# A change to a kernel

A Trainium2 kernel in Tile for eight cores. Each change is traced through the code before it is run; then its result is given, and at the end why.

## The inputs

From the reference program:

~~~python
kernel_name = 'mk_flamingo_gated_d1_seqx_r4_59b707'
~~~

The reference program's inputs, by name, type and shape, before any split over the cores:

~~~text
x: bfloat16 [4, 512, 256]
ctx_1024: bfloat16 [4, 512, 256]
g_xattn: bfloat16 [1]
g_ffn: bfloat16 [1]
L0_xattn_wq: bfloat16 [256, 256]
L0_xattn_bq: bfloat16 [256]
L0_xattn_wk: bfloat16 [256, 256]
L0_xattn_bk: bfloat16 [256]
L0_xattn_wv: bfloat16 [256, 256]
L0_xattn_bv: bfloat16 [256]
L0_ffn_Wq: bfloat16 [256, 256]
L0_ffn_Wk_c: bfloat16 [256, 64]
L0_ffn_Wv_c: bfloat16 [256, 64]
L0_ffn_Wk: bfloat16 [64, 256]
L0_ffn_Wv: bfloat16 [64, 256]
L0_ffn_Wo: bfloat16 [256, 256]
L0_ffn_W_shared_in: bfloat16 [256, 1024]
L0_ffn_W_shared_out: bfloat16 [512, 256]
L0_ffn_W1_shared: bfloat16 [256, 1024]
L0_ffn_W2_experts: bfloat16 [8, 512, 256]
L0_ffn_Wg_gate: bfloat16 [256, 2]
L0_ffn_We_gate: bfloat16 [256, 8]
L0_ffn_group_bias: bfloat16 [2]
L0_ffn_expert_bias: bfloat16 [8]
L0_ffn_norm1_w: bfloat16 [256]
L0_ffn_norm2_w: bfloat16 [256]
~~~

## The kernel

This version passes the check below.

~~~python
import numpy as np
import ml_dtypes
import concourse.bass as bass
import concourse.tile as tile
from concourse.masks import make_identity
from concourse import mybir
from concourse.libnrt import (
    PhysicalAddress,
    get_dma_mask_from_physical,
    logical_to_physical_core_id,
)
from concourse.kernels.custom_comms.operand import DstId, remote_transfer
F32 = mybir.dt.float32
F16 = mybir.dt.float16
BF = mybir.dt.bfloat16
AF = mybir.ActivationFunctionType
OP = mybir.AluOpType
AX = mybir.AxisListType
BATCH = ("core_a", "core_b")
def input_shard_spec():
    return {
        "x": (BATCH, "hbm", None),
        "ctx_1024": (BATCH, None, None),
    }
def _tables():
    ident = np.eye(128)
    mask = np.zeros((128, 4, 128), np.float32)
    for h in range(8):
        mask[h * 16:(h + 1) * 16, h % 4, :] = 1
    p = np.arange(128) % 16
    inv = 1.0 / 10000.0 ** (np.arange(0, 16, 2, dtype=np.float32) / 16)
    ang = np.arange(512, dtype=np.float32)[None, :] * inv[p // 2][:, None].astype(np.float32)
    rope = np.stack([np.cos(ang), np.sin(ang)], 1).reshape(128, 2, 2, 256)
    rope = np.ascontiguousarray(rope.transpose(2, 0, 1, 3)).astype(np.float32)
    return ident, mask, rope
def _engines(mask, n, skip=0):
    es = [e for e in range(16) if mask >> e & 1 and not skip >> e & 1][:n]
    assert len(es) == n
    return sum(1 << e for e in es)
SHIFT1 = 10.0
SHIFT2 = 40.0
SUM_MAX = 1e25
class Kern:
    def __init__(self, tc, ins, outs):
        self.tc, self.nc, self.ins, self.outs = tc, tc.nc, ins, outs
    def load(self):
        nc, ins, cp = self.nc, self.ins, self.cp
        _, mask, rope = _tables()
        t = lambda shape, dt, name: cp.tile(shape, dt, name=name)
        I = lambda k: ins["L0_xattn_" + k]
        Fn = lambda k: ins["L0_ffn_" + k]
        bc = lambda ap, n: ap[:].rearrange("(o n) -> o n", o=1).broadcast_to([128, n])
        rows = lambda ap: ap[:, :].rearrange("(c p) o -> p c o", p=128)
        self.x_bf = t([128, 2, 256], BF, "x_bf")
        nc.sync.dma_start(out=self.x_bf[:], in_=ins["x"][0].rearrange("(c p) d -> p c d", p=128))
        self.wnat = {k: t([128, 2, 256], BF, "n" + k) for k in ("wk", "wq", "wv")}
        nc.scalar.dma_start(out=self.wnat["wk"][:], in_=rows(I("wk")))
        nc.sync.dma_start(out=self.wnat["wq"][:], in_=rows(I("wq")))
        self.ctx = t([128, 4, 256], BF, "ctx")
        nc.sync.dma_start(out=self.ctx[:], in_=ins["ctx_1024"][0].rearrange("(c p) d -> p c d", p=128))
        self.bias = t([128, 3, 256], BF, "bias")
        nc.sync.dma_start(out=self.bias[:, 1, :], in_=bc(I("bk"), 256))
        nc.sync.dma_start(out=self.bias[:, 0, :], in_=bc(I("bq"), 256))
        self.mask = t([128, 4, 128], F16, "mask")
        nc.sync.dma_start(out=self.mask[:], in_=nc.inline_tensor(mask.astype(np.float16), name="hmask")[:])
        nc.sync.dma_start(out=self.wnat["wv"][:], in_=rows(I("wv")))
        nc.sync.dma_start(out=self.bias[:, 2, :], in_=bc(I("bv"), 256))
        self.warm = t([128, 1], F32, "warm")
        nc.vector.memset(self.warm[:], 0.0)
        nc.scalar.activation(self.warm[:], self.warm[:], AF.Exp)
        self.ident = t([128, 128], BF, "ident")
        make_identity(nc, self.ident[:])
        self.identh = t([128, 128], F16, "identh")
        nc.gpsimd.tensor_copy(self.identh[:], self.ident[:])
        self.eps = t([128, 1], F32, "eps")
        nc.vector.memset(self.eps[:], 1e-6)
        self.mhalf = t([128, 2], F32, "mhalf")
        nc.gpsimd.memset(self.mhalf[:], -0.5)
        self.avg = t([128, 1], BF, "avg")
        nc.vector.memset(self.avg[:], 1.0 / 128)
        self.idle = t([128, 512], BF, "idle")
        nc.vector.memset(self.idle[:], 0.0)
        self.keep_warm(6)
        self.one = t([128, 1], BF, "one")
        nc.vector.memset(self.one[:], 1.0)
        self.g = t([128, 2], BF, "g")
        self.tg = t([128, 2], F32, "tg")
    def load_late(self):
        nc, ins, cp = self.nc, self.ins, self.cp
        rope = _tables()[2]
        t = lambda shape, dt, name: cp.tile(shape, dt, name=name)
        Fn = lambda k: ins["L0_ffn_" + k]
        bc = lambda ap, n: ap[:].rearrange("(o n) -> o n", o=1).broadcast_to([128, n])
        rows = lambda ap: ap[:, :].rearrange("(c p) o -> p c o", p=128)
        self.Wc = t([128, 2, 128], BF, "Wc")
        nc.sync.dma_start(out=self.Wc[:, :, 0:64], in_=rows(Fn("Wk_c")))
        nc.sync.dma_start(out=self.Wc[:, :, 64:128], in_=rows(Fn("Wv_c")))
        self.Wkv = t([128, 256], BF, "Wkv")
        nc.sync.dma_start(out=self.Wkv[0:64, :], in_=Fn("Wk")[:, :])
        nc.sync.dma_start(out=self.Wkv[64:128, :], in_=Fn("Wv")[:, :])
        self.Wq = t([128, 2, 256], BF, "Wq")
        nc.sync.dma_start(out=self.Wq[:], in_=rows(Fn("Wq")))
        self.rope = t([128, 2, 256], F32, "rope")
        half = nc.sync.partition_id() % 2
        rt = nc.inline_tensor(rope, name="ropetab")
        nc.sync.dma_start(out=self.rope[:], in_=rt[bass.ds(half, 1)].rearrange("o p a t -> (o p) a t"))
        self.Wo = t([128, 2, 256], BF, "Wo")
        nc.sync.dma_start(out=self.Wo[:], in_=rows(Fn("Wo")))
        nc.gpsimd.dma_start(out=self.g[:, 0:1], in_=bc(ins["g_xattn"], 1))
        nc.gpsimd.dma_start(out=self.g[:, 1:2], in_=bc(ins["g_ffn"], 1))
        self.n1 = t([128, 256], BF, "n1")
        nc.gpsimd.dma_start(out=self.n1[:], in_=bc(Fn("norm1_w"), 256))
        self.n2 = t([128, 256], BF, "n2")
        nc.gpsimd.dma_start(out=self.n2[:], in_=bc(Fn("norm2_w"), 256))
        self.Wg = t([128, 2, 10], BF, "Wg")
        nc.gpsimd.dma_start(out=self.Wg[:, :, 0:2], in_=rows(Fn("Wg_gate")))
        nc.gpsimd.dma_start(out=self.Wg[:, :, 2:10], in_=rows(Fn("We_gate")))
        self.gb = t([128, 10], BF, "gb")
        nc.gpsimd.dma_start(out=self.gb[:, 0:2], in_=bc(Fn("group_bias"), 2))
        nc.gpsimd.dma_start(out=self.gb[:, 2:10], in_=bc(Fn("expert_bias"), 8))
        self.W1 = t([128, 2, 1024], BF, "W1")
        nc.sync.dma_start(out=self.W1[:], in_=rows(Fn("W1_shared")))
        self.Ws = t([128, 2, 1024], BF, "Ws")
        nc.sync.dma_start(out=self.Ws[:], in_=rows(Fn("W_shared_in")))
        self.Wso = t([128, 4, 256], BF, "Wso")
        nc.sync.dma_start(out=self.Wso[:], in_=rows(Fn("W_shared_out")))
        self.W2 = t([128, 8, 4, 256], BF, "W2")
        for j in range(4):
            nc.sync.dma_start(
                out=self.W2[:, 2 * j:2 * j + 2], in_=Fn("W2_experts")[2 * j:2 * j + 2].rearrange("e (c p) d -> p e c d", p=128))
    def evac(self, eng, dst, src, scale=1.0):
        nc = self.nc
        if eng == "act":
            nc.scalar.activation(dst, src, AF.Copy, scale=scale)
        elif scale == 1.0:
            nc.vector.tensor_copy(dst, src)
        else:
            nc.vector.tensor_scalar(dst, src, scale, None, op0=OP.mult)
    def wtile(self, shape, dt, name):
        return self.wp.tile(shape, dt, name=name, tag="w")
    def stile(self, shape, dt, name):
        return self.scp.tile(shape, dt, name=name, tag="s")
    def ftile(self, shape, dt, name):
        return self.fp.tile(shape, dt, name=name, tag="f")
    def otile(self, shape, dt, name):
        return self.op.tile(shape, dt, name=name, tag="o")
    def transpose2(self, dst, src, eng, ps=None):
        nc = self.nc
        if ps is None:
            ps = self.wtile([128, 2, 128], F16, "tps")
        for c in range(2):
            nc.tensor.transpose(ps[:, c, :], src[:, c * 128:(c + 1) * 128], self.identh[:])
        self.evac(eng, dst, ps[:])
    def qblocks(self, dst, qT, grp):
        src = qT.rearrange("p (o t) -> p o t", o=1).broadcast_to([128, 4, 128])
        self.nc.vector.tensor_tensor(dst[:, grp], src, self.mask[:], op=OP.mult)
    def keep_warm(self, n):
        ps = self.wtile([128, 512], F32, "warm_ps")
        for _ in range(n):
            self.nc.tensor.matmul(ps[:], lhsT=self.idle[:, 0:128], rhs=self.idle[:], start=True, stop=True)
    def pad(self, i, n, cols=512):
        if i not in self.score:
            self.score[i] = self.stile([128, 8, 128], F32, "s_ps")
        for _ in range(n):
            self.nc.tensor.matmul(self.score[i][:, 0:cols // 128, :], lhsT=self.idle[:, 0:128], rhs=self.idle[:, 0:cols],
                                  start=True, stop=True)
    def S(self, i, pad=0):
        nc = self.nc
        qblk, grp, kt, _, _, _, shift = self.steps[i]
        self.pad(i, min(pad, 1), pad)
        s = self.score.pop(i)
        for a in range(2):
            r = slice(64 * a, 64 * a + 64)
            nc.tensor.matmul(s[:, 4 * a:4 * a + 4, :], lhsT=kt()[r], rhs=qblk()[r, grp, :, :], start=True, stop=True)
        p = self.pp.tile([128, 8, 128], BF, name="p_sb")
        self.exp = nc.scalar.activation(p[:], s[:], AF.Exp, bias=-shift).ins
        self.probs[i] = p
    def P(self, i):
        nc = self.nc
        _, grp, _, v, o_ps, first, _ = self.steps[i]
        p = self.probs.pop(i)
        for h in range(8):
            nc.tensor.matmul(o_ps()[:, h, :], lhsT=p[:, h, :], rhs=v()[:, grp * 8 + h, :],
                             start=first and h == 0, stop=True, skip_group_check=True)
    def normalized(self, o, o_ps, grp, slot):
        nc = self.nc
        rc = self.rcs[:, slot, grp * 8:grp * 8 + 8].rearrange("p (h o) -> p h o", o=1)
        nc.vector.reciprocal(rc, o_ps[:, :, 16:17])
        nc.vector.tensor_tensor(o.rearrange("p (h e) -> p h e", h=8), o_ps[:, :, 0:16],
                                rc.broadcast_to([128, 8, 16]), op=OP.mult)
    def start(self):
        tc, nc = self.tc, self.nc
        t = lambda shape, dt, name: self.cp.tile(shape, dt, name=name)
        self.rcs = t([128, 4, 16], F32, "rcs")
        st = t([128, 2, 6], F32, "bst")
        mv = t([128, 2, 2], F32, "bmv")
        rs = t([128, 2], F32, "brs")
        for qt in range(2):
            nc.vector.bn_stats(st[:, qt, :], self.x_bf[:, qt, :])
        for qt in range(2):
            nc.vector.bn_aggr(mv[:, qt, :], st[:, qt, :])
        nc.vector.tensor_scalar(rs[:], mv[:, :, 1], 1e-5, None, op0=OP.add)
        self.pow0 = nc.gpsimd.tensor_tensor(rs[:], rs[:], self.mhalf[:], op=OP.pow).ins
        wT = {}
        wT["wk"] = self.wtrans("wk", self.wtile, "dve")
        wT["wq"] = self.wtrans("wq", self.wtile, "act")
        ctxT = [t([128, 2, 256], BF, "ctxT%d" % i) for i in range(2)]
        xn = [t([128, 256], F16, "xn%d" % i) for i in range(2)]
        xnT = [t([128, 2, 128], F16, "xnT%d" % i) for i in range(2)]
        def context(half):
            ps = self.stile([128, 2, 256], BF, "cps")
            for ic in range(2):
                for c in range(2):
                    nc.tensor.transpose(ps[:, ic, c * 128:(c + 1) * 128],
                                        self.ctx[:, 2 * half + c, ic * 128:(ic + 1) * 128], self.ident[:])
            self.evac("act", ctxT[half][:], ps[:])
        for qt in range(2):
            nc.vector.tensor_scalar(xn[qt][:], self.x_bf[:, qt, :], mv[:, qt, 0:1], rs[:, qt:qt + 1],
                                    op0=OP.subtract, op1=OP.mult)
        context(0)
        self.transpose2(xnT[0][:], xn[0][:], "dve", self.otile([128, 2, 128], F16, "xps"))
        bps = self.wtile([128, 4], F32, "bps")
        bcol = t([128, 4], F32, "bcol")
        for j in range(4):
            nc.tensor.matmul(bps[:, j:j + 1], lhsT=self.bias[:, j // 2, (j % 2) * 128:(j % 2 + 1) * 128], rhs=self.avg[:],
                             start=True, stop=True, skip_group_check=True)
        nc.vector.tensor_copy(bcol[:], bps[:])
        context(1)
        kT = [t([128, 512], F16, "kT%d" % g) for g in range(2)]
        qT = [[t([128, 128], F16, "qT%d%d" % (g, i)) for i in range(2)] for g in range(2)]
        self.qblk = [[t([128, 2, 4, 128], F16, "qblk%d%d" % (a, i)) for i in range(2)] for a in range(2)]
        self.kT1 = kT
        self.v1 = [t([128, 16, 17], BF, "v%d" % c) for c in range(4)]
        for c in range(4):
            nc.gpsimd.memset(self.v1[c][:, :, 16:17], 1.0)
        for qt in range(2):
            nc.gpsimd.memset(self.vv[qt][0][:, :, 16:17], 1.0)
        def queries(grp, qt):
            ps = self.wtile([128, 128], F32, "pq")
            for ic in range(2):
                nc.tensor.matmul(ps[:], lhsT=wT["wq"][:, ic, grp * 128:(grp + 1) * 128], rhs=xnT[qt][:, ic, :],
                                 start=(ic == 0), stop=(ic == 1))
            nc.vector.tensor_scalar(qT[grp][qt][:], ps[:], bcol[:, grp:grp + 1], 0.25, op0=OP.add, op1=OP.mult)
            self.qblocks(self.qblk[0][qt], qT[grp][qt][:], grp)
        def keys(grp, half, eng):
            ps = self.wtile([128, 256], F32, "pk")
            for ic in range(2):
                nc.tensor.matmul(ps[:], lhsT=wT["wk"][:, ic, grp * 128:(grp + 1) * 128], rhs=ctxT[half][:, ic, :],
                                 start=(ic == 0), stop=(ic == 1))
            dst, b = kT[grp][:, half * 256:(half + 1) * 256], bcol[:, 2 + grp:3 + grp]
            if eng == "act":
                nc.scalar.activation(dst, ps[:], AF.Identity, bias=b)
            else:
                nc.vector.tensor_scalar(dst, ps[:], b, None, op0=OP.add)
        def values(c):
            ps = (self.wtile if c >= 2 else self.otile)([128, 256], F32, "pv")
            for ic in range(2):
                nc.tensor.matmul(ps[:], lhsT=ctxT[c // 2][:, ic, (c % 2) * 128:(c % 2 + 1) * 128], rhs=wT["wv"][:, ic, :],
                                 start=(ic == 0), stop=(ic == 1))
            nc.vector.tensor_tensor(self.v1[c][:, :, 0:16], ps[:].rearrange("p (h e) -> p h e", h=16),
                                    self.bias[:, 2, :].rearrange("p (h e) -> p h e", h=16), op=OP.add)
        queries(0, 0)
        keys(0, 0, "act")
        keys(0, 1, "dve")
        queries(1, 0)
        self.S(0)
        self.S(1)
        wT["wv"] = self.wtrans("wv", self.otile, "dve")
        keys(1, 0, "dve")
        keys(1, 1, "dve")
        self.S(2)
        values(0)
        values(1)
        values(2)
        self.S(3)
        self.P(0)
        values(3)
        self.S(4)
        self.P(1)
        self.transpose2(xnT[1][:], xn[1][:], "dve")
        queries(0, 1)
        queries(1, 1)
        self.P(2)
    def wtrans(self, k, pool, eng):
        nc = self.nc
        ps = pool([128, 2, 256], BF, "wps")
        for oc in range(2):
            for ic in range(2):
                nc.tensor.transpose(ps[:, ic, oc * 128:(oc + 1) * 128],
                                    self.wnat[k][:, oc, ic * 128:(ic + 1) * 128], self.ident[:])
        w = self.cp.tile([128, 2, 256], BF, name="T" + k)
        self.evac(eng, w[:], ps[:])
        return w
    def compose(self):
        nc = self.nc
        with self.tc.issue_after(self.exp):
            nc.scalar.activation(self.tg[:], self.g[:], AF.Tanh)
        t = lambda shape, dt, name: self.cp.tile(shape, dt, name=name)
        pair = lambda ap: ap.rearrange("p (a two) -> p a two", two=2)
        ps = self.wtile([128, 2, 128], BF, "pwc")
        for ic in range(2):
            nc.tensor.transpose(ps[:, ic, :], self.Wc[:, ic, :], self.ident[:])
        WcT = t([128, 2, 128], BF, "WcT")
        nc.vector.tensor_copy(WcT[:], ps[:])
        yield
        self.Wkr = t([128, 2, 2, 256], F16, "Wkr")
        self.Wvf = t([128, 2, 256], F16, "Wvf")
        for ic in range(2):
            ps = self.wtile([128, 256], F32, "pwk")
            nc.tensor.matmul(ps[:], lhsT=WcT[0:64, ic, :], rhs=self.Wkv[0:64, :], start=True, stop=True)
            nc.vector.tensor_copy(self.Wkr[:, ic, 0, :], ps[:])
            d, s = pair(self.Wkr[:, ic, 1, :]), pair(self.Wkr[:, ic, 0, :])
            nc.gpsimd.tensor_scalar(d[:, :, 0], s[:, :, 1], -1.0, None, op0=OP.mult)
            nc.gpsimd.tensor_copy(d[:, :, 1], s[:, :, 0])
            ps = self.wtile([128, 256], F32, "pwv")
            nc.tensor.matmul(ps[:], lhsT=WcT[64:128, ic, :], rhs=self.Wkv[64:128, :], start=True, stop=True)
            nc.vector.tensor_copy(self.Wvf[:, ic, :], ps[:])
            yield
        self.Wqr = t([128, 2, 2, 256], BF, "Wqr")
        with self.tc.issue_after(self.pow0):
            for ic in range(2):
                nc.gpsimd.tensor_scalar(self.Wqr[:, ic, 0, :], self.Wq[:, ic, :], 0.25, None, op0=OP.mult)
                d, s = pair(self.Wqr[:, ic, 1, :]), pair(self.Wqr[:, ic, 0, :])
                nc.gpsimd.tensor_scalar(d[:, :, 0], s[:, :, 1], -1.0, None, op0=OP.mult)
                nc.gpsimd.tensor_copy(d[:, :, 1], s[:, :, 0])
            self.n2g = t([128, 256], F32, "n2g")
            nc.gpsimd.tensor_scalar(self.n2g[:], self.n2[:], self.tg[:, 1:2], None, op0=OP.mult)
    def middle(self, qt, exchange=True):
        nc, sp = self.nc, self.sp
        ev = "act" if qt else "dve"
        x1 = self.x1[qt]
        st = sp.tile([128, 2, 6], F32, name="cst")
        o = sp.tile([128, 256], F32, name="o_sb")
        for grp in range(2):
            gs = slice(grp * 128, (grp + 1) * 128)
            self.normalized(o[:, gs], self.o1[qt, grp], grp, qt)
            nc.vector.scalar_tensor_tensor(x1[:, gs], o[:, gs], self.tg[:, 0:1], self.x_bf[:, qt, gs], op0=OP.mult, op1=OP.add)
            nc.vector.bn_stats(st[:, grp, :], x1[:, gs])
            if grp == 0:
                yield
        mv = sp.tile([128, 2], F32, name="cmv")
        nc.vector.bn_aggr(mv[:], st[:])
        rs = sp.tile([128, 1], F32, name="crs")
        nc.vector.tensor_scalar(rs[:], mv[:, 1:2], 1e-5, None, op0=OP.add)
        nc.gpsimd.tensor_tensor(rs[:], rs[:], self.mhalf[:, 0:1], op=OP.pow)
        srch = sp.tile([128, 256], F16, name="srch")
        nc.vector.tensor_scalar(srch[:], x1[:], mv[:, 0:1], rs[:], op0=OP.subtract, op1=OP.mult)
        yield
        srcT = sp.tile([128, 2, 128], F16, name="srcT")
        self.transpose2(srcT[:], srch[:], "dve")
        yield
        rt = self.rope[:, :, qt * 128:(qt + 1) * 128]
        kown, vown = self.kk[qt][0], self.vv[qt][0]
        self.rotated(kown[:], self.Wkr, srcT, rt)
        ps = self.wtile([128, 256], F32, "pv2")
        for ic in range(2):
            nc.tensor.matmul(ps[:], lhsT=srcT[:, ic, :], rhs=self.Wvf[:, ic, :], start=(ic == 0), stop=(ic == 1))
        self.evac(ev, vown[:, :, 0:16], ps[:].rearrange("p (h e) -> p h e", h=16))
        if exchange:
            self.send([qt], self.cc.sems[qt])
        yield
        q2T = sp.tile([128, 2, 128], F16, name="q2T")
        self.rotated(q2T[:], self.Wqr, srcT, rt)
        for grp in range(2):
            self.qblocks(self.qblk[1][qt], q2T[:, grp, :], grp)
        nc.gpsimd.tensor_scalar(self.src[qt][:], x1[:], mv[:, 0:1], rs[:], op0=OP.subtract, op1=OP.mult)
    def rotated(self, dst, w, srcT, rt):
        nc = self.nc
        ps = self.wtile([128, 2, 2, 128], F32, "prot")
        for grp in range(2):
            for a in range(2):
                for ic in range(2):
                    nc.tensor.matmul(ps[:, grp, a, :], lhsT=w[:, ic, a, grp * 128:(grp + 1) * 128], rhs=srcT[:, ic, :],
                                     start=(ic == 0), stop=(ic == 1), skip_group_check=True)
        m = self.sp.tile([128, 2, 2, 128], F16, name="rot")
        rt = rt.rearrange("p (o a) t -> p o a t", o=1).broadcast_to([128, 2, 2, 128])
        nc.vector.tensor_tensor(m[:], ps[:], rt, op=OP.mult)
        nc.vector.tensor_tensor(dst, m[:, :, 0, :], m[:, :, 1, :], op=OP.add)
    def arms(self):
        for arm in self.tc.SwitchCoreId([mybir.EngineType.Pool], n=256):
            par = arm.node_id_4 & 1
            phys = [logical_to_physical_core_id(arm.logical - arm.logical % 8 + r, par, trn_type="TRN2") for r in range(8)]
            yield arm, phys, arm.logical % 8
    def send(self, qts, sem):
        cc = self.cc
        for arm, phys, me in self.arms():
            pa = PhysicalAddress.from_phys(phys[me ^ 1])
            mask = get_dma_mask_from_physical(phys[me], phys[me ^ 1])
            to = [DstId(rid=arm.pa.rid, pnc=pa.pnc)]
            m1 = _engines(mask, 8)
            m2 = _engines(mask, 8, m1)
            for qt in qts:
                (kown, koth), (vown, voth) = self.kk[qt], self.vv[qt]
                cc.remote_dma_fused([
                    remote_transfer(dst_ids=to, dma_engine_mask=m1, remote_sem=sem.sem, src=kown[:], dst=koth[:]),
                    remote_transfer(dst_ids=to, dma_engine_mask=m2, remote_sem=sem.sem, src=vown[:], dst=voth[:]),
                ])
        cc.wait_inc(sem, 16 * len(qts), acquire=[a for qt in qts for a in (self.kk[qt][1][:], self.vv[qt][1][:])])
    def rms_scale(self, u, name, eng):
        nc, sp = self.nc, self.sp
        junk = sp.tile([128, 256], BF, name="junk")
        ss = sp.tile([128, 1], F32, name="ss" + name)
        if eng == "act":
            nc.scalar.activation(junk[:], u, AF.Square, scale=1.0 / 16, accum_out=ss[:])
        else:
            nc.vector.scalar_tensor_tensor(junk[:], u, 1.0 / 256, u, op0=OP.mult, op1=OP.mult, accum_out=ss[:])
        rs = sp.tile([128, 1], F32, name="rr" + name)
        nc.vector.tensor_scalar(rs[:], ss[:], 1e-6, None, op0=OP.add)
        nc.gpsimd.tensor_tensor(rs[:], rs[:], self.mhalf[:, 0:1], op=OP.pow)
        return rs
    def hidden(self, w, fT, name, qt):
        nc = self.nc
        tile = self.wtile if self.fp is None else self.ftile
        ps = [tile([128, 4, 128], F32, name + "ab"[a]) for a in range(2)]
        for a in range(2):
            for c in range(4):
                for ic in range(2):
                    nc.tensor.matmul(ps[a][:, c, :], lhsT=w[:, ic, a * 512 + c * 128:a * 512 + (c + 1) * 128],
                                     rhs=fT[:, ic, :], start=(ic == 0), stop=(ic == 1), skip_group_check=True)
        return ps
    def swiglu(self, ps, name, pool):
        nc, sp = self.nc, self.sp
        th = sp.tile([128, 4, 128], F32, name="th")
        self.tanh = nc.scalar.activation(th[:], ps[0][:, :, :], AF.Tanh, scale=0.5).ins
        h = sp.tile([128, 4, 128], BF, name="hT" + name)
        u = sp.tile([128, 4, 128], F32, name="su")
        nc.vector.scalar_tensor_tensor(u[:], th[:], 1.0, ps[0][:, :, :], op0=OP.add, op1=OP.mult)
        if pool:
            bb = sp.tile([128, 4, 128], F32, name="bb")
            nc.scalar.activation(bb[:], ps[1][:, :, :], AF.Copy, scale=0.5)
            nc.gpsimd.tensor_tensor(h[:], u[:], bb[:], op=OP.mult)
        else:
            nc.vector.scalar_tensor_tensor(h[:], u[:], 0.5, ps[1][:, :, :], op0=OP.mult, op1=OP.mult)
        return h
    def gates(self, fT, tile):
        nc, sp = self.nc, self.sp
        ps = tile([128, 10], F32, "pg")
        for ic in range(2):
            nc.tensor.matmul(ps[:], lhsT=fT[:, ic, :], rhs=self.Wg[:, ic, :], start=(ic == 0), stop=(ic == 1))
        lg = sp.tile([128, 10], F32, name="lg")
        nc.vector.tensor_tensor(lg[:], ps[:], self.gb[:], op=OP.add)
        yield
        ng = sp.tile([128, 1], F32, name="ng")
        nc.vector.tensor_reduce(ng[:], lg[:, 0:2], axis=AX.X, op=OP.max, negate=True)
        pen = sp.tile([128, 2], F32, name="pen")
        nc.vector.tensor_scalar(pen[:, 0:1], lg[:, 0:1], lg[:, 1:2], -1e30, op0=OP.is_lt, op1=OP.mult)
        nc.vector.tensor_scalar(pen[:, 1:2], lg[:, 0:1], lg[:, 1:2], -1e30, op0=OP.is_ge, op1=OP.mult)
        eg = sp.tile([128, 2], F32, name="eg")
        sg = sp.tile([128, 1], F32, name="sg")
        nc.scalar.activation(eg[:], lg[:, 0:2], AF.Exp, bias=ng[:], accum_out=sg[:])
        le = sp.tile([128, 2, 4], F32, name="le")
        nc.vector.tensor_tensor(le[:], lg[:, 2:10].rearrange("p (a b) -> p a b", a=2),
                                pen[:].rearrange("p (a o) -> p a o", o=1).broadcast_to([128, 2, 4]), op=OP.add)
        lef = le[:].rearrange("p a b -> p (a b)")
        yield
        m8 = sp.tile([128, 8], F32, name="m8")
        nc.vector.max(m8[:], lef)
        yield
        ne = sp.tile([128, 1], F32, name="ne")
        nc.vector.tensor_scalar(ne[:], m8[:, 0:1], -1.0, None, op0=OP.mult)
        nc.vector.memset(m8[:, 2:8], 3e38)
        ee = sp.tile([128, 8], F32, name="ee")
        se = sp.tile([128, 1], F32, name="se")
        nc.scalar.activation(ee[:], lef, AF.Exp, bias=ne[:], accum_out=se[:])
        rep = sp.tile([128, 8], F32, name="rep")
        nc.vector.match_replace(out=rep[:], in_to_replace=m8[:], in_values=lef, imm_value=3.3e38)
        yield
        den = sp.tile([128, 1], F32, name="den")
        nc.vector.tensor_tensor(den[:], sg[:], se[:], op=OP.mult)
        nc.vector.reciprocal(den[:], den[:])
        keep = sp.tile([128, 8], F32, name="keep")
        nc.vector.scalar_tensor_tensor(keep[:], rep[:], 3.2e38, ee[:], op0=OP.is_ge, op1=OP.mult)
        yield
        w = sp.tile([128, 8], F32, name="wexp")
        nc.vector.tensor_scalar(w[:], keep[:], den[:], None, op0=OP.mult)
        self.wexp = w
    def ffn(self, qt):
        nc, sp = self.nc, self.sp
        ev = "act" if qt else "dve"
        tile = self.wtile
        sa = sp.tile([128, 256], F16, name="sa")
        for grp in range(2):
            self.normalized(sa[:, grp * 128:(grp + 1) * 128], self.o2[qt, grp], grp, 2 + qt)
            yield
        saT = sp.tile([128, 2, 128], F16, name="saT")
        self.transpose2(saT[:], sa[:], ev, tile([128, 2, 128], F16, "tps"))
        yield
        ps = tile([128, 256], F32, "po")
        for ic in range(2):
            nc.tensor.matmul(ps[:], lhsT=saT[:, ic, :], rhs=self.Wo[:, ic, :], start=(ic == 0), stop=(ic == 1))
        u = sp.tile([128, 256], F32, name="u1")
        nc.vector.tensor_tensor(u[:], ps[:], self.src[qt][:], op=OP.add)
        yield
        rs = self.rms_scale(u[:], "a", ev)
        f = sp.tile([128, 256], F16, name="f16")
        nc.vector.scalar_tensor_tensor(f[:], u[:], rs[:], self.n1[:], op0=OP.mult, op1=OP.mult)
        fT = sp.tile([128, 2, 128], F16, name="fT")
        self.transpose2(fT[:], f[:], ev, tile([128, 2, 128], F16, "tps"))
        yield
        for _ in self.gates(fT, tile):
            pass
        w = self.wexp
        h = self.swiglu(self.hidden(self.W1, fT, "h1", qt), "r", False)
        yield
        sh = self.swiglu(self.hidden(self.Ws, fT, "h2", qt), "s", True)
        if qt == 1:
            dm = sp.tile([128, 1], F32, name="dm")
            with self.tc.issue_after(self.tanh):
                nc.scalar.activation(dm[:], self.eps[:], AF.Sqrt)
        yield
        ps = (self.otile if qt else self.wtile)([128, 256], F32, "psh")
        nc.tensor.matmul(ps[:], lhsT=self.identh[:], rhs=f[:], start=True, stop=False)
        acc = sp.tile([128, 256], F32, name="acc")
        first = True
        for b in range(4):
            ep = self.ftile([128, 2, 256], F32, "pe")[:, :, :]
            for c in range(4):
                nc.tensor.matmul(ep, lhsT=h[:, c, :], rhs=self.W2[:, 2 * b:2 * b + 2, c, :], start=(c == 0), stop=(c == 3))
            ys = []
            for j in range(2):
                e = 2 * b + j
                if b % 2 == 0:
                    y = sp.tile([128, 256], F16, name="ye%d" % j)
                    nc.scalar.activation(y[:], ep[:, j, :], AF.Copy, scale=w[:, e:e + 1])
                    ys.append(y)
                elif first:
                    first = False
                    nc.vector.tensor_scalar(acc[:], ep[:, j, :], w[:, e:e + 1], None, op0=OP.mult)
                else:
                    nc.vector.scalar_tensor_tensor(acc[:], ep[:, j, :], w[:, e:e + 1], acc[:], op0=OP.mult, op1=OP.add)
            if b % 2 == 0:
                held = ys
            if b % 2 == 1:
                for y in held:
                    nc.tensor.matmul(ps[:], lhsT=self.identh[:], rhs=y[:], start=False, stop=False)
            yield
        for c in range(4):
            nc.tensor.matmul(ps[:], lhsT=sh[:, c, :], rhs=self.Wso[:, c, :], start=False, stop=(c == 3))
        nc.vector.tensor_tensor(acc[:], ps[:], acc[:], op=OP.add)
        if qt == 0:
            rs = self.rms_scale(acc[:], "b", "dve")
        else:
            ss = sp.tile([128, 1], F32, name="ssb1")
            junk = sp.tile([128, 256], BF, name="junk")
            nc.scalar.activation(junk[:], acc[:], AF.Square, scale=1.0 / 16, accum_out=ss[:])
            sq = sp.tile([128, 1], F32, name="sqb")
            nc.scalar.activation(sq[:], ss[:], AF.Sqrt, bias=self.eps[:])
            rs = sp.tile([128, 1], F32, name="rsb")
            nc.vector.reciprocal(rs[:], sq[:])
        z = sp.tile([128, 256], F32, name="z")
        nc.vector.tensor_tensor(z[:], acc[:], self.n2g[:], op=OP.mult)
        yield
        nc.vector.scalar_tensor_tensor(self.yout[qt][:], z[:], rs[:], self.x1[qt][:], op0=OP.mult, op1=OP.add)
    def gather(self, sems, every, eng):
        tc, nc, cc = self.tc, self.nc, self.cc
        for arm, phys, me in self.arms():
            pa = PhysicalAddress.from_phys(phys[0])
            mask = _engines(get_dma_mask_from_physical(phys[me], phys[0]), 8)
            for qt in range(2):
                cc.remote_dma(every[qt][:, me], self.yout[qt][:], remote_sem=sems[qt], pid=pa.pnc,
                              routing_id=arm.pa.rid, dma_engine_mask=mask)
            if me == 0:
                for qt in range(2):
                    cc.wait_inc(sems[qt], 64, acquire=[every[qt][:]])
        out = self.outs[0][:, :, :].rearrange("a b d -> (a b d)").rearrange("(r c p d) -> c p r d", r=8, c=2, p=128)
        with tc.If(nc.partition_id() == 0):
            for qt in range(2):
                eng.dma_start(out=out[qt], in_=every[qt][:])
    def check_sums(self):
        nc, cc = self.nc, self.cc
        t = lambda shape, dt, name: self.cp.tile(shape, dt, name=name)
        rcs = self.rcs[:].rearrange("p a b -> p (a b)")
        ok = t([128, 64], F32, "ok")
        nc.vector.tensor_scalar(ok[:], rcs, 1.0 / SUM_MAX, None, op0=OP.is_ge)
        both = t([128, 64], F32, "okboth")
        cnt = t([128, 1], F32, "okcnt")
        nc.vector.scalar_tensor_tensor(both[:], rcs, SUM_MAX, ok[:], op0=OP.is_le, op1=OP.mult, accum_out=cnt[:])
        cntb = t([128, 1], BF, "okcntb")
        nc.vector.tensor_copy(cntb[:], cnt[:])
        ps = self.wtile([1, 1], F32, "okps")
        nc.tensor.matmul(ps[:], lhsT=cntb[:], rhs=self.one[:], start=True, stop=True)
        mine = t([1, 16], F32, "okmine")
        nc.vector.tensor_copy(mine[:], ps[:].broadcast_to([1, 16]))
        cc.remote_dma_broadcast_einops(self.okall[:], mine[:], remote_sem=cc.sems[4], repeat="R p f -> S p R f")
    def redo_if_unsafe(self):
        nc, tc, cc = self.nc, self.tc, self.cc
        t = lambda shape, dt, name: self.cp.tile(shape, dt, name=name)
        cc.wait_inc(cc.sems[4], 16, acquire=[self.okall[:]])
        tot = t([1, 1], F32, "oktot")
        nc.vector.tensor_reduce(tot[:], self.okall[:, :, 0], axis=AX.X, op=OP.add)
        bad = t([1, 1], mybir.dt.int32, "bad")
        nc.vector.tensor_scalar(bad[:], tot[:], 8 * 128 * 64 - 0.5, None, op0=OP.is_lt)
        rv = nc.values_load(bad[0:1, 0:1], min_val=0, max_val=1)
        with tc.If(rv > 0):
            self.redo()
    def attend_exact(self, qblk, kts, vts):
        nc, sp = self.nc, self.sp
        o_ps = [self.otile([128, 8, 17], F32, "o_ps") for _ in range(2)]
        for h in range(16):
            s = self.ftile([128, 512], F32, "sx")
            for j, kt in enumerate(kts):
                r = slice(h % 8 // 4 * 64, h % 8 // 4 * 64 + 64)
                nc.tensor.matmul(s[:, j * 128:(j + 1) * 128], lhsT=qblk[r, h // 8, h % 4, :],
                                 rhs=kt[h // 8][r], start=(j == 0), stop=(j == 3), skip_group_check=True)
            mx = sp.tile([128, 1], F32, name="mx")
            nc.vector.tensor_reduce(mx[:], s[:], axis=AX.X, op=OP.max, negate=True)
            p = sp.tile([128, 512], BF, name="px")
            nc.scalar.activation(p[:], s[:], AF.Exp, bias=mx[:])
            pt = self.wtile([128, 4, 128], BF, "ptx")
            for j in range(4):
                nc.tensor.transpose(pt[:, j, :], p[:, j * 128:(j + 1) * 128], self.ident[:])
            ptb = sp.tile([128, 4, 128], BF, name="ptx_sb")
            nc.vector.tensor_copy(ptb[:], pt[:])
            for j in range(4):
                nc.tensor.matmul(o_ps[h // 8][:, h % 8, :], lhsT=ptb[:, j, :], rhs=vts[j][:, h, :],
                                 start=(j == 0), stop=(j == 3), skip_group_check=True)
        return o_ps
    def redo(self):
        cc = self.cc
        chunk = lambda g, c: self.kT1[g][:, c * 128:(c + 1) * 128]
        for qt in range(2):
            self.o1[qt, 0], self.o1[qt, 1] = self.attend_exact(self.qblk[0][qt], [[chunk(g, c) for g in range(2)] for c in range(4)], self.v1)
            for _ in self.middle(qt, False):
                pass
        self.send([0, 1], cc.sems[5])
        kts = [[self.kk[q][o][:, g, :] for g in range(2)] for o in range(2) for q in range(2)]
        vts = [self.vv[q][o] for o in range(2) for q in range(2)]
        for qt in range(2):
            self.o2[qt, 0], self.o2[qt, 1] = self.attend_exact(self.qblk[1][qt], kts, vts)
            for _ in self.ffn(qt):
                pass
        self.gather([cc.sems[6], cc.sems[7]], self.every[2:4], self.nc.gpsimd)
    def run(self):
        nc = self.nc
        t = lambda shape, dt, name: self.cp.tile(shape, dt, name=name)
        self.x1 = [t([128, 256], F32, "x1_%d" % i) for i in range(2)]
        self.src = [t([128, 256], F32, "src%d" % i) for i in range(2)]
        self.o1, self.o2, self.probs, self.score, self.steps = {}, {}, {}, {}, []
        def acc(store, *key):
            def get():
                if key not in store:
                    store[key] = self.otile([128, 8, 17], F32, "o_ps")
                return store[key]
            return get
        for qt in range(2):
            for grp in range(2):
                for c in range(4):
                    self.steps.append((lambda qt=qt: self.qblk[0][qt], grp,
                                       lambda grp=grp, c=c: self.kT1[grp][:, c * 128:(c + 1) * 128],
                                       lambda c=c: self.v1[c], acc(self.o1, qt, grp), c == 0, SHIFT1))
        order = [[(kq, oth, grp) for kq in range(2) for oth in range(2) for grp in range(2)],
                 [(kq, oth, grp) for grp in range(2) for kq in range(2) for oth in range(2)]]
        for qt in range(2):
            for kq, oth, grp in order[qt]:
                self.steps.append((lambda qt=qt: self.qblk[1][qt], grp,
                                   lambda kq=kq, oth=oth, grp=grp: self.kk[kq][oth][:, grp, :],
                                   lambda kq=kq, oth=oth: self.vv[kq][oth], acc(self.o2, qt, grp),
                                   (kq, oth) == (0, 0), SHIFT2))
        self.spool = self.tc.psum_pool(name="sps", bufs=2)
        self.scp = self.spool.__enter__()
        E = mybir.EngineType
        S, P = self.S, self.P
        with self.tc.manual_schedule(engines={E.Activation, E.DVE, E.PE, E.Pool, E.SP}):
            self.load()
            self.start()
            self.load_late()
        with self.tc.manual_schedule(engines={E.PE}):
            m = [self.middle(0), self.middle(1)]
            comp = self.compose()
            f = [self.ffn(0), self.ffn(1)]
            def go(g, n=1):
                for _ in range(n):
                    next(g, None)
            extras = {
                5: [(comp, 1), (m[0], 1)], 6: [(comp, 1)], 7: [(comp, 1)], 8: [(comp, 1)],
                9: [(m[0], 1)], 13: [(m[0], 1), (m[1], 1)], 14: [(m[0], 1)], 15: [(m[0], 1)],
                17: [(m[1], 1)],
                24: [(f[0], 1)], 25: [(f[0], 1)], 26: [(f[0], 1)], 27: [(f[0], 1)], 29: [(f[0], 1), (f[1], 1)],
                30: [(f[0], 1)],
            }
            lean = [5, 8, 10, 11, 12, 16, 17, 18, 22, 23, 24, 25, 26, 27, 28, 29]
            for i in range(5, 32):
                if i == 17:
                    P(15)
                if i != 21:
                    S(i, 384 if i in lean else 0)
                if i not in (17, 20, 21):
                    P(i - 2)
                for g, n in extras.get(i, []):
                    go(g, n)
                if i == 19:
                    P(18)
                    self.pad(20, 3)
                    P(19)
                    go(m[1])
                    self.pad(20, 2)
                    go(m[1])
                    self.pad(20, 1)
                if i == 20:
                    S(21)
                    go(m[1])
            P(30)
            P(31)
            go(f[1])
            self.spool.__exit__(None, None, None)
            with self.tc.psum_pool(name="fps", bufs=4) as self.fp:
                for k, n in [(0, 1), (1, 1), (0, 1), (1, 1), (0, 2), (1, 1), (0, 1), (1, 2), (0, 2), (1, 20)]:
                    go(f[k], n)
                self.check_sums()
                self.gather(self.cc.sems[2:4], self.every[0:2], nc.sync)
        with self.tc.psum_pool(name="xps", bufs=4) as self.fp:
            self.redo_if_unsafe()
def kernel(tc, ins, outs):
    nc = tc.nc
    k = Kern(tc, ins, outs)
    with (
        tc.sbuf_pool(name="const", bufs=1) as k.cp,
        tc.sbuf_pool(name="work", bufs=2) as k.sp,
        tc.sbuf_pool(name="probs", bufs=6) as k.pp,
        tc.psum_pool(name="wps", bufs=2) as k.wp,
        tc.psum_pool(name="ops", bufs=2) as k.op,
    ):
        k.fp = None
        t = lambda shape, dt, name: k.cp.tile(shape, dt, name=name)
        k.kk = [[t([128, 2, 128], F16, "k%d%d" % (i, a)) for a in range(2)] for i in range(2)]
        k.vv = [[t([128, 16, 17], BF, "vv%d%d" % (i, a)) for a in range(2)] for i in range(2)]
        k.every = [t([128, 8, 256], BF, "every%d" % i) for i in range(4)]
        k.yout = [t([128, 256], BF, "yout%d" % i) for i in range(2)]
        k.okall = t([1, 8, 16], F32, "okall")
        shared = [k.okall[:], *[a[:] for a in k.every], *[k.kk[i][1][:] for i in range(2)], *[k.vv[i][1][:] for i in range(2)]]
        with tc.collective(replica_groups=[list(range(8))], shared_outs=shared, sems=8) as k.cc:
            k.run()
~~~

## The check

Each version is built for the chip and then run in the instruction-level simulator with its race detector on. The run must end, and the outputs must be finite and agree with the reference within bounds. A version can fail by a data race, a semaphore race, a deadlock, NaN or inf, wrong values, a read of memory that it has not written, or a refusal by the build. The simulator fills memory that was never written with NaN and refuses most reads of bytes that still belong to an earlier tile. Tile gives a tile its slot at its first write; tiles of one tag take their slots in the order in which the code first writes them, while other ready work may be reordered; a deadlock over slots is found when the kernel is built.

## Change 1, to the kernel above

~~~diff
--- before.py
+++ after.py
@@ -351,7 +351,8 @@
         yield
         rt = self.rope[:, :, qt * 128:(qt + 1) * 128]
         kown, vown = self.kk[qt][0], self.vv[qt][0]
-        self.rotated(kown[:], self.Wkr, srcT, rt)
+        for g, n in [(0, 2)] if qt == 0 else [(0, 1), (1, 1)]:
+            self.rotated(kown, self.Wkr, srcT, rt, g, n)
         ps = self.wtile([128, 256], F32, "pv2")
         for ic in range(2):
             nc.tensor.matmul(ps[:], lhsT=srcT[:, ic, :], rhs=self.Wvf[:, ic, :], start=(ic == 0), stop=(ic == 1))
@@ -360,22 +361,22 @@
             self.send([qt], self.cc.sems[qt])
         yield
         q2T = sp.tile([128, 2, 128], F16, name="q2T")
-        self.rotated(q2T[:], self.Wqr, srcT, rt)
+        self.rotated(q2T, self.Wqr, srcT, rt, 0, 2)
         for grp in range(2):
             self.qblocks(self.qblk[1][qt], q2T[:, grp, :], grp)
         nc.gpsimd.tensor_scalar(self.src[qt][:], x1[:], mv[:, 0:1], rs[:], op0=OP.subtract, op1=OP.mult)
-    def rotated(self, dst, w, srcT, rt):
-        nc = self.nc
-        ps = self.wtile([128, 2, 2, 128], F32, "prot")
-        for grp in range(2):
+    def rotated(self, dst, w, srcT, rt, g0, n):
+        nc = self.nc
+        ps = self.wtile([128, n, 2, 128], F32, "prot")
+        for g in range(n):
             for a in range(2):
                 for ic in range(2):
-                    nc.tensor.matmul(ps[:, grp, a, :], lhsT=w[:, ic, a, grp * 128:(grp + 1) * 128], rhs=srcT[:, ic, :],
+                    nc.tensor.matmul(ps[:, g, a, :], lhsT=w[:, ic, a, (g0 + g) * 128:(g0 + g + 1) * 128], rhs=srcT[:, ic, :],
                                      start=(ic == 0), stop=(ic == 1), skip_group_check=True)
-        m = self.sp.tile([128, 2, 2, 128], F16, name="rot")
-        rt = rt.rearrange("p (o a) t -> p o a t", o=1).broadcast_to([128, 2, 2, 128])
+        m = self.sp.tile([128, n, 2, 128], F16, name="rot%d" % n)
+        rt = rt.rearrange("p (o a) t -> p o a t", o=1).broadcast_to([128, n, 2, 128])
         nc.vector.tensor_tensor(m[:], ps[:], rt, op=OP.mult)
-        nc.vector.tensor_tensor(dst, m[:, :, 0, :], m[:, :, 1, :], op=OP.add)
+        nc.vector.tensor_tensor(dst[:, g0:g0 + n, :], m[:, :, 0, :], m[:, :, 1, :], op=OP.add)
     def arms(self):
         for arm in self.tc.SwitchCoreId([mybir.EngineType.Pool], n=256):
             par = arm.node_id_4 & 1
@@ -427,7 +428,7 @@
         nc.vector.scalar_tensor_tensor(u[:], th[:], 1.0, ps[0][:, :, :], op0=OP.add, op1=OP.mult)
         if pool:
             bb = sp.tile([128, 4, 128], F32, name="bb")
-            nc.scalar.activation(bb[:], ps[1][:, :, :], AF.Copy, scale=0.5)
+            self.half = nc.scalar.activation(bb[:], ps[1][:, :, :], AF.Copy, scale=0.5).ins
             nc.gpsimd.tensor_tensor(h[:], u[:], bb[:], op=OP.mult)
         else:
             nc.vector.scalar_tensor_tensor(h[:], u[:], 0.5, ps[1][:, :, :], op0=OP.mult, op1=OP.mult)
@@ -461,7 +462,7 @@
         nc.vector.memset(m8[:, 2:8], 3e38)
         ee = sp.tile([128, 8], F32, name="ee")
         se = sp.tile([128, 1], F32, name="se")
-        nc.scalar.activation(ee[:], lef, AF.Exp, bias=ne[:], accum_out=se[:])
+        self.gate = nc.scalar.activation(ee[:], lef, AF.Exp, bias=ne[:], accum_out=se[:]).ins
         rep = sp.tile([128, 8], F32, name="rep")
         nc.vector.match_replace(out=rep[:], in_to_replace=m8[:], in_values=lef, imm_value=3.3e38)
         yield
@@ -505,7 +506,7 @@
         sh = self.swiglu(self.hidden(self.Ws, fT, "h2", qt), "s", True)
         if qt == 1:
             dm = sp.tile([128, 1], F32, name="dm")
-            with self.tc.issue_after(self.tanh):
+            with self.tc.issue_after(self.half), self.tc.issue_after(self.gate):
                 nc.scalar.activation(dm[:], self.eps[:], AF.Sqrt)
         yield
         ps = (self.otile if qt else self.wtile)([128, 256], F32, "psh")
@@ -672,19 +673,21 @@
                 for _ in range(n):
                     next(g, None)
             extras = {
-                5: [(comp, 1), (m[0], 1)], 6: [(comp, 1)], 7: [(comp, 1)], 8: [(comp, 1)],
-                9: [(m[0], 1)], 13: [(m[0], 1), (m[1], 1)], 14: [(m[0], 1)], 15: [(m[0], 1)],
-                17: [(m[1], 1)],
+                5: [(comp, 1), (m[0], 1)], 6: [(comp, 1)], 8: [(comp, 1)], 9: [(m[0], 1)], 10: [(comp, 1)],
+                12: [(m[0], 1)], 13: [(m[0], 1)], 14: [(m[0], 1), (m[1], 1)], 17: [(m[1], 1)],
                 24: [(f[0], 1)], 25: [(f[0], 1)], 26: [(f[0], 1)], 27: [(f[0], 1)], 29: [(f[0], 1), (f[1], 1)],
-                30: [(f[0], 1)],
+                31: [(f[0], 1)],
             }
-            lean = [5, 8, 10, 11, 12, 16, 17, 18, 22, 23, 24, 25, 26, 27, 28, 29]
+            pads = {i: 512 for i in [5, 7, 9, 10, 11, 12, 16, 17, 18, 22, 23, 24, 25, 26, 27, 28, 29]}
+            for i in [6, 8, 30]:
+                pads[i] = 256
+            early = [9, 17, 25, 29]
             for i in range(5, 32):
-                if i == 17:
-                    P(15)
+                if i in early:
+                    P(i - 2)
                 if i != 21:
-                    S(i, 384 if i in lean else 0)
-                if i not in (17, 20, 21):
+                    S(i, pads.get(i, 0))
+                if i not in early + [20, 21]:
                     P(i - 2)
                 for g, n in extras.get(i, []):
                     go(g, n)
@@ -695,7 +698,6 @@
                     go(m[1])
                     self.pad(20, 2)
                     go(m[1])
-                    self.pad(20, 1)
                 if i == 20:
                     S(21)
                     go(m[1])
@@ -704,7 +706,7 @@
             go(f[1])
             self.spool.__exit__(None, None, None)
             with self.tc.psum_pool(name="fps", bufs=4) as self.fp:
-                for k, n in [(0, 1), (1, 1), (0, 1), (1, 1), (0, 2), (1, 1), (0, 1), (1, 2), (0, 2), (1, 20)]:
+                for k, n in [(0, 1), (1, 2), (0, 2), (1, 1), (0, 1), (1, 2), (0, 3), (1, 20)]:
                     go(f[k], n)
                 self.check_sums()
                 self.gather(self.cc.sems[2:4], self.every[0:2], nc.sync)
~~~

### Trace

1. Hunks in order.
- `middle`: key projection becomes one call `(0, 2)` for qt 0 and two calls `(0, 1), (1, 1)` for qt 1. It touches `kk[qt][0]`.
- `rotated`: takes `g0, n`; "w" tile `[128, n, 2, 128]`, SBUF tile `rot%d`, destination `dst[:, g0:g0 + n, :]`.
- `swiglu` and `gates`: record `self.half` and `self.gate`.
- `ffn`: the dummy Sqrt sits under two nested `issue_after` blocks.
- `run`: `extras`, pad widths (512 and 256), `early`, one removed `pad(20, 1)`, and a new list for the tail. These touch tags "s", "w", "o" and "f".

2. `rotated` shapes. With n=1, `ps` is 1·2·128 fp32 = 1 KiB in one bank; with n=2 it is 2 KiB, exactly one bank. Weight columns `(g0 + g) * 128` give 0..127 and then 128..255 for the two qt-1 calls. `rt` is `[128, 2, 128]`, viewed `p o a t` and broadcast to `[128, n, 2, 128]`; the view is rebound only inside the call, so the second call receives the original. `dst` is now the tile (`kown`, `q2T`), and `dst[:, 1:2, :]` is `[128, 1, 128]`, matching `m[:, :, 0, :]`. Both callers were changed. The multiply reads one PSUM input and one SBUF input, both from partition 0.

3. Do the start flags inside `prot` destroy a neighbour's sum? The Trainium skill's PSUM page says a first matmul clears the written-bits of the whole bank but not the data. Each (g, a) pair runs ic=0 then ic=1 before the next begins, so no open sum is cut. It closes there.

4. Are all of kk[1][0]'s bytes written before the send and S(20)? Both calls precede `self.send([qt], ...)`, and S(20), S(21) read columns 0 and 1 of the tile after m[1]'s fourth trip at i=19. Tile tracks these accesses. The new tag `rot1` adds two slots of 512 B per partition, against const tiles of which the largest, `W2`, is 16 KiB; growth is small.

5. Trips of `middle(0)`. It now runs at 5, 9, 12, 13, 14: five trips, as many as it has bodies. Trip 1 reads o1[0,0]: P(3) runs in i=5 before extras. Trip 2 reads o1[0,1]: is P(7) already traced at i=9? Nine is in `early`, so `P(i - 2)` is P(7), before S(9) and extras. Trip 4 at 13 needs `Wkr` and `Wvf`; `compose` runs at 5, 6, 8, 10, so its third trip (ic=1) is at 8 and `Wqr` at 10. Trip 5 at 14 fills qblk[1][0], and S(16) comes at 16. `tg` is written by the compose trip listed first at 5.

6. Trips of `middle(1)`: 14, 17, then two inside `if i == 19`, and one at 20. Trip 1 reads o1[1,0], whose last writer P(11) ran at 13. Trip 2 at 17 needs P(15), which runs early at 17. Trip 5 at 20 writes qblk[1][1] ahead of S(24).

7. Is each P called exactly once? i=5..19 gives P(3)..P(17), with 9 and 17 only in the early branch. At 19, P(18) and P(19) are explicit; 20 and 21 are excluded. i=22..31 gives P(20)..P(29), with 25 and 29 early only; then P(30), P(31). No repeat and no gap. An early P(i-2) needs only exp(i-2), which hangs on S(i-2), already ahead on PE.

8. "o" slots, two banks. P(8) at 10 needs o1[0,0] released at 5; P(12) at 14 needs o1[0,1], released by trip 2 at 9. P(16) at 18 needs o1[1,0], released by the m[1] trip moved to 14; P(17) at 19 needs o1[1,1], read at 17. P(24) at 26 needs o2[0,0], read by f[0] at 24 after P(22). P(28) at 30 needs o2[0,1], read by f[0] at 25 after early P(23). f[1] at 29 reads o2[1,0] after early P(27). Every release precedes the claim in PE order, so no slot cycle.

9. Pads. `cols=512` writes `[:, 0:4, :]`, 2 KiB, one bank; 256 writes two blocks. `idle` is `[128, 512]`, so the rhs is within bounds and set to zero. S then overwrites with `start=True`, on the same engine, whose matmuls complete in program order per the TensorE page. Without `pad(20, 1)`, score[20] still exists from `pad(20, 3)` and S(20) pops it; `pads` holds neither 20 nor 21.

10. "probs" has six buffers. Around 20 to 22, tiles 20, 21 and 22 are live before P(20): three. No shortage.

11. Tail. `ffn` has 13 trips: two normalizations, saT, po, fT, gates plus h, sh, four expert pairs, z, output. f[0] has six trips after i=31 and f[1] two after P(31). The list gives f[0] trip 7; f[1] 3, 4; f[0] 8, 9; f[1] 5; f[0] 10; f[1] 6, 7; f[0] 11, 12, 13; f[1] 8 to the end. All finish.

12. "w" slots in the tail: f[0]'s `psh` is claimed at trip 8 and held to trip 12. Between, f[1] claims `tps` (trip 5) and `pg` (trip 6). Could the second claim wait on `psh`? Slots come from a free pool, and `tps` is emptied by its evacuation before `pg` needs it; `hidden` uses `ftile`, because `self.fp` is set. No dependency of that evacuation reaches f[0] trip 12. At i=31 f[0] trip 6 still has `self.fp` None and takes both "w" banks after `pg` is read, with no long-lived "w" tile then.

13. "f" has four banks: h2a, h2b, then pe tiles, then h1 and h2 pairs of f[1], each read by DVE or ScalarE work depending only on earlier PE work. f[0]'s held `ye0`, `ye1` from b=2 (trip 10) are consumed at trip 11; f[1] writes its own only from trip 8, after f[0] has ended. `hTr`, `hTs`, `wexp`, `fT` have two buffers and two live users.

14. `self.half` and `self.gate`: who sets them before the dummy Sqrt? In f[1], trip 6 runs `gates` and trip 7 runs `swiglu(..., "s", True)` just before the block, so both name earlier ScalarE instructions. Two backward NoSync edges make no cycle. `redo` runs the same order and sets them anew. Neither name shadows a method. `dm` is never read, so its place affects no value.

15. Exchange: send(0) moves to i=13, ahead of m[1]'s first trip, which has no Pool work. The order send(0), send(1), gather is kept on every core, with `sems` and counts untouched; nothing before send(0) waits on the peer.

16. Weighing: no fault was met. The riskiest accesses are the "o" bank reads, above all f[1]'s read of o2[1,0] at 29; P(27) is called ahead of it. Next is "w" with `psh` held, closed by the free slot that `tps` returns. The forecast is a pass.

Verdict before the run: it passes the check (chance of passing: 92 in 100).

### Result

The version passed the check.

## Why change 1 passed

A near version read memory that it had not written, or went out of bounds:

~~~text
concourse.bass_interp.WorkerFailure: Worker process crashed during simulation: 1 (exit code 1), 2 (exit code 1), 3 (exit code 1), 4 (exit code 1), 5 (exit code 1), 6 (exit code 1), 7 (exit code 1), 8 (exit code 1)
Worker 1 raised RuntimeError: Attempt to read data for sbuf tensor yout0_121 (id: 18) accessed memory that's uninitialized
(The other workers' errors are in this exception's `raised`, and on stderr.)
~~~

From that version to this one:

~~~diff
--- before.py
+++ after.py
@@ -707,5 +707,5 @@
             self.spool.__exit__(None, None, None)
             with self.tc.psum_pool(name="fps", bufs=4) as self.fp:
-                for k, n in [(0, 1), (1, 2), (0, 2), (1, 1), (0, 1), (1, 2), (0, 2), (1, 20)]:
+                for k, n in [(0, 1), (1, 2), (0, 2), (1, 1), (0, 1), (1, 2), (0, 3), (1, 20)]:
                     go(f[k], n)
                 self.check_sums()
~~~

`ffn` has twelve yields on its path: two in the normalization loop, one each after `saT`, `u`, `fT`, `h` and `sh`, four in the expert loop, and one after `z`. The write of `self.yout[qt][:]` stands after the last, so it takes thirteen `next` calls.

`f[0]` gets six in the main loop, at i = 24, 25, 26, 27, 29 and 31. The tail list must give the other seven: `(0, 1)`, `(0, 2)`, `(0, 1)` and `(0, 3)` sum to seven. The passing kernel before the change also gave 6 + 7.

The near version differs only in `(0, 2)` for `(0, 3)`. That is twelve calls, and the thirteenth body is never traced. `gather` then sends `self.yout[qt][:]` for qt 0 from a tile nobody wrote, and the message names `yout0_121` as uninitialized. Python itself raises nothing at that point, because a generator left unfinished is silent. `f[1]` is safe by its `(1, 20)`, which drains it through `next(g, None)`.

The rule, that every traced body must be reached before its output is read, follows from the code. The message confirms the missing write.

On a chip. No chip run of this version is shown, and a pass in the simulator leaves that open.

The trace in hindsight. The forecast was right. Step 11 decided it: "`ffn` has 13 trips", and its tail recount gives f[0]'s last trips as "11, 12, 13"; the near version stops at trip 12 and lacks trip 13. Step 16 ranked the "o" bank reads as riskiest rather than this count, but step 11 had already closed it. The pass settles the open doubts about slots in steps 8, 12 and 13 for the build. Step 4 left the space total unsummed, and step 12 leaned on how the free pool hands out slots.

To carry over. When a change reschedules generator trips over several lists, count the yields and sum the trips given to each generator, since a missing last trip leaves its output unwritten.
